# A change to a kernel

A Trainium2 kernel in raw Bass. Each change is traced through the code before it is run; then its result is given, and at the end why.

## The inputs

The reference program's inputs, by name, type and shape:

~~~text
L0_attn_x: float32 [2, 4096, 256]
L0_attn_sin: float32 [1024, 16]
L0_attn_cos: float32 [1024, 16]
L0_attn_decay: float32 [16, 2, 1]
L0_attn_Wq: float32 [256, 256]
L0_attn_Wv: float32 [256, 256]
L0_attn_Wo: float32 [256, 256]
L0_attn_Wg: float32 [256, 256]
L0_attn_ln_g: float32 [256]
L0_attn_ln_b: float32 [256]
L0_ffn_gate_W: float32 [256, 8]
L0_ffn_W1: float32 [8, 256, 512]
L0_ffn_b1: float32 [8, 512]
L0_ffn_W2: float32 [8, 512, 256]
L0_ffn_b2: float32 [8, 256]
~~~

## The kernel

This version passes the check below. Parts that the changes do not touch are left out, as marked.

~~~python
from contextlib import ExitStack
import concourse.bass as bass
from concourse import mybir
F32 = mybir.dt.float32
F16 = mybir.dt.float16
U32 = mybir.dt.uint32
I32 = mybir.dt.int32
ALU = mybir.AluOpType
ACT = mybir.ActivationFunctionType
AX_X = mybir.AxisListType.X
P = 128
D = 256
DC = D // P
E = 8
HID = 512
HC = HID // P
TOKENS = 8192
BLK = 512
NB = TOKENS // BLK
BLOCKS_PER_SEQ = 8
S = BLK // P
TILE = 256
TS = TILE // P
REGION = TOKENS + TILE
TILES = (2 * TOKENS + E * (TILE - 1)) // TILE
ROW = 528
ROWF = ROW // 2
META = 2 * D // 2
NO_TOKEN = 20000.0
WSCALE = 64.0
LN_EPS = 1e-05
W_Q, W_V, W_G, W_O = range(4)
def wait(eng, sem, value, beside=None):
    if not isinstance(value, int) or value > 0:
        if beside is not None and not isinstance(value, int):
            eng.wait_ge(*beside)
        eng.wait_ge(sem, value)
def build_attend(nc, io, keep):
# ... lines 39 to 41 left out
    with ExitStack() as ctx:
        def sb(name, shape, dt):
            return ctx.enter_context(nc.sbuf_tensor(name, shape, dt))
        def sem(name):
            return ctx.enter_context(nc.semaphore(name))
        ident = sb("ident", [P, P], F32)
        tri_ones = sb("tri_ones", [P, 2, P], F16)
        count_acc = sb("count_acc", [P, E], F16)
# ... lines 50 to 75 left out
        row = [sb(f"row_{u}", [P, S, ROWF], F32) for u in range(2)]
        x1_new = [sb(f"x1_new_{u}", [P, S * D], F32) for u in range(2)]
        x1T = sb("x1T", [P, DC * BLK], F32)
        wf32 = sb("wf32", [P, DC * HID], F32)
        bn_y = sb("bn_y", [P, S, 6], F32)
# ... lines 81 to 95 left out
        ps_a = ctx.enter_context(nc.psum_tensor("ps_a", [P, 3 * BLK], F32))
        ps_b = ctx.enter_context(nc.psum_tensor("ps_b", [P, 3 * BLK], F32))
        ps_t = ctx.enter_context(nc.psum_tensor("ps_t", [P, 2 * BLK], F32))
        vqg = [ps_a, ps_b]
        ps_n = ps_t[:, 0:E]
        yT = ps_a[:, 0:2 * BLK]
        ps_logits = ps_a[:, 2 * BLK:2 * BLK + S * E]
# ... lines 103 to 115 left out
        projected = sem("projected")
        silu_done = sem("silu_done")
        scanned = sem("scanned")
        y_done = sem("y_done")
        carried = sem("carried")
        y_by_token = sem("y_by_token")
# ... lines 122 to 135 left out
        out_projected = sem("out_projected")
        residual = sem("residual")
        x1_done = sem("x1_done")
        row_hi = sem("row_hi")
        row_lo = sem("row_lo")
        x1_by_channel = sem("x1_by_channel")
        x1T_done = sem("x1T_done")
        routed = sem("routed")
        top_done = sem("top_done")
        top_kept = sem("top_kept")
        index_done = sem("index_done")
        chosen_done = sem("chosen_done")
        onehot_done = sem("onehot_done")
        mask_done = sem("mask_done")
        summed = sem("summed")
        counted = sem("counted")
        pos_done = sem("pos_done")
        pos_read = sem("pos_read")
        picked_done = sem("picked_done")
        slots_done = sem("slots_done")
        meta_done = sem("meta_done")
        token_next = sem("token_next")
        wf_scaled = sem("wf_scaled")
        wf_hi_done = sem("wf_hi_done")
        wf_lo_done = sem("wf_lo_done")
        slots_of = sb("slots_of", [P, E], F32)
        tiles_i = sb("tiles_i", [P, E], I32)
        tiles_of = sb("tiles_of", [P, E], F32)
        tiles_to = sb("tiles_to", [P, E], F32)
        skip_rows = sb("skip_rows", [P, E], F32)
        tail_f = sb("tail_f", [P, E], F32)
        tail_i = sb("tail_i", [P, E], I32)
        NT = NB * S
        at = TS * ROWF
        blank = gate[0][:, 0:at].rearrange("p (s w) -> p s w", s=TS)
        offset_f = gate[0][:, at:at + TILES]
        total = gate[0][:, at + TILES:at + TILES + NT]
        inv = gate[0][:, at + TILES + NT:at + TILES + 2 * NT]
        behind = gate[1][:, 0:TILES * E].rearrange("p (t e) -> p t e", e=E)
        prob = gate[1][:, TILES * E:TILES * E + 2 * NT].rearrange("p (t k) -> p t k", k=2)
        skipped = yn[:, 0:TILES * E].rearrange("p (t e) -> p t e", e=E)
        dif = x1T[:, 0:NT * E].rearrange("p (t e) -> p t e", e=E)
        total_slots = sem("total_slots")
        tail_done = sem("tail_done")
        table_step = sem("table_step")
        blanked = sem("blanked")
        dif_done = sem("dif_done")
        exp_done = sem("exp_done")
        N_PAR = 12
        def pipeline(eng, step):
            for i in range(4):
                step(i // 2, i % 2, True, i >= 1, i >= 2, i >= 3)
            with eng.Fori(2, NB // 2 - 1) as j:
                for u in range(2):
                    step(j, u, True, True, True, True)
            for u in range(2):
                step(NB // 2 - 1, u, True, True, True, True)
            step(NB // 2, 0, False, True, True, True)
            step(NB // 2, 1, False, False, True, True)
            step(NB // 2 + 1, 0, False, False, False, True)
        block = ctx.enter_context(nc.Block())
        @block.sync
        def _(sp):
            def keep_x1(b, u):
                sp.dma_start(x1[:, bass.ds(b * S * D, S * D)], x1_new[u][:, :]).then_inc(x1_kept[u], 16)
            def load(j, u):
                i = 2 * j + u
                wait(sp, x_hi, i - 1)
                wait(sp, x_lo, i - 1)
                sp.dma_start(xT32[u][:, :], io["xT"][i]).then_inc(xT_in[u], 16)
                if not (isinstance(i, int) and i == 0):
                    load_tokens(i - 1, 1 - u)
            def load_tokens(b, u):
                wait(sp, x1_done, b - 1)
                sp.dma_start(x_tok[u][:, :].rearrange("p (s d) -> p s d", s=S),
                             io["x_tok"][b]).then_inc(xtok_in[u], 16)
                if not (isinstance(b, int) and b < 2):
                    keep_x1(b - 2, u)
            load(0, 0)
            for dst, src in ((lam[:, :], io["lam"]), (keep_state[:, :], io["keep_state"]),
                             (ln_gb[:, :, :], io["ln_gb"]), (ident[:, :], io["ident"]),
                             (tri_ones[:, :, :], io["tri_ones"]), (iota_e[:, :], io["iota_e"]),
                             (region_base[:, :], io["region_base"]), (token0[:, :], io["token0"]),
                             (gate_w[:, :, :], io["gate_w"]), (tile_iota[:, :], io["tile_iota"]),
                             (keep["ident16"][:, :], io["ident16"]), (keep["b1"][:, :], io["b1"])):
                sp.dma_start(dst, src).then_inc(par_in, 16)
            for i in range(1, 4):
                load(i // 2, i % 2)
            with sp.Fori(2, NB // 2) as j:
                for u in range(2):
                    load(j, u)
            load_tokens(NB - 1, 1)
            for u in range(2):
                sp.wait_ge(x1_done, NB - 1 + u)
                keep_x1(NB - 2 + u, u)
            sp.wait_ge(tail_done, 1)
            for e in range(E):
                first = sp.value_load(tail_i[0:1, e:e + 1], min_val=0, max_val=E * REGION - TILE)
                sp.dma_start(region[bass.ds(first, TILE), :].rearrange("(s p) w -> p s w", p=P),
                             blank.bitcast(F16)).then_inc(blanked, 16)
            sp.dma_start(region[E * REGION:E * REGION + TILE, :].rearrange("(s p) w -> p s w", p=P),
                         blank.bitcast(F16)).then_inc(blanked, 16)
            for u in range(2):
                sp.wait_ge(x1_kept[u], 16 * NB // 2)
            sp.wait_ge(blanked, 16 * (E + 1))
        @block.tensor
        def _(pe):
            pe.wait_ge(wa_lo_done, 2)
            def project(c, parts=(0, 1, 2)):
                for n in parts:
                    w = (W_V, W_Q, W_G)[n]
                    dst = vqg[c][:, n * BLK:(n + 1) * BLK]
                    m = 0
                    for k in range(DC):
                        for a, b in ((wa_hi, xT_hi), (wa_lo, xT_hi), (wa_hi, xT_lo)):
                            last = nc.tensor.matmul(dst, a[:, w, k, c * P:(c + 1) * P], b[:, k, :],
                                                    start=(m == 0), stop=(m == 3 * DC - 1))
                            m += 1
                if 2 in parts:
                    last.then_inc(projected, 1)
            def enter(i):
                wait(pe, x_hi, i + 1)
                wait(pe, x_lo, i + 1)
                wait(pe, y_done, 2 * i - 1)
                project(1, (0,))
            enter(0)
            project(1, (1,))
            pe.wait_ge(par_in, 16 * N_PAR)
            pe.wait_ge(set_done, 1)
            def step(j, u, now, prev, prev2, prev3):
                i = 2 * j + u
                more = now and not (isinstance(i, int) and i == NB - 1)
                if now:
                    wait(pe, silu_done, 2 * i - 1)
                    project(1, (2,))
                if prev:
                    wait(pe, y_normed, i)
                    wait(pe, residual, i - 1)
                    for c in range(DC):
                        for s in range(S):
                            last = nc.tensor.transpose(
                                ps_t[:, c * BLK + s * P:c * BLK + (s + 1) * P],
                                yn[:, s * D + c * P:s * D + (c + 1) * P], ident[:, :])
                    last.then_inc(yn_by_channel, 1)
                if now:
                    wait(pe, silu_done, 2 * i)
                    project(0, (0, 1))
                if prev3:
                    wait(pe, mask_done, i - 2)
                    wait(pe, counted, i - 3)
                    for s in range(S):
                        dst = ps_pos[:, s * E:(s + 1) * E]
                        nc.tensor.matmul(dst, tri_ones[:, 0, :], mask[:, s, :], start=True, stop=False)
                        for before in range(s):
                            nc.tensor.matmul(dst, tri_ones[:, 1, :], mask[:, before, :], start=False, stop=False)
                        last = nc.tensor.matmul(dst, tri_ones[:, 1, :], count_acc[:, :], start=False, stop=True)
                    last.then_inc(pos_done, 1)
                if now:
                    if prev3:
                        wait(pe, pos_read, i - 2)
                    project(0, (2,))
                if prev:
                    wait(pe, zlo_done, 2 * i - 1)
                    for s in range(S):
                        m = 0
                        for c in range(DC):
                            for a, b in ((z_hi, wa_hi), (z_hi, wa_lo), (z_lo, wa_hi)):
                                if s == 0 and c == 1 and m == 3:
                                    wait(pe, zhi_done, 2 * i)
                                if s == 0 and c == 1 and a is z_lo:
                                    wait(pe, zlo_done, 2 * i)
                                last = nc.tensor.matmul(ps_t[:, s * D:(s + 1) * D], a[:, c, s * P:(s + 1) * P],
                                                        b[:, W_O, c, :], start=(m == 0), stop=(m == 3 * DC - 1))
                                m += 1
                    last.then_inc(out_projected, 1)
                if now:
                    wait(pe, y_done, 2 * i + 2)
                    for s in range(S):
                        for c in range(DC):
                            last = nc.tensor.transpose(yT[:, s * D + c * P:s * D + (c + 1) * P],
                                                       y[:, c, s * P:(s + 1) * P], ident[:, :])
                    last.then_inc(y_by_token, 1)
                if more:
                    enter(i + 1)
                if prev2:
                    wait(pe, x1_done, i - 1)
                    if prev:
                        wait(pe, residual, i)
                    for c in range(DC):
                        for s in range(S):
                            last = nc.tensor.transpose(
                                ps_t[:, c * BLK + s * P:c * BLK + (s + 1) * P],
                                x1_new[u][:, s * D + c * P:s * D + (c + 1) * P], ident[:, :])
                    last.then_inc(x1_by_channel, 1)
                if more:
                    project(1, (1,))
                if prev2:
                    wait(pe, x1T_done, i - 1)
                    if now:
                        wait(pe, silu_done, 2 * i + 2)
                    if not now:
                        wait(pe, pos_read, i - 2)
                    for s in range(S):
                        for c in range(DC):
                            last = nc.tensor.matmul(ps_logits[:, s * E:(s + 1) * E],
                                                    x1T[:, c * BLK + s * P:c * BLK + (s + 1) * P],
                                                    gate_w[:, c, :], start=(c == 0), stop=(c == DC - 1))
                    last.then_inc(routed, 1)
            pipeline(pe, step)
            pe.wait_ge(counted, NB)
            nc.tensor.matmul(ps_n, tri_ones[:, 1, :], count_acc[:, :], start=True,
                             stop=True).then_inc(total_slots, 1)
        @block.vector
        def _(dve):
            v = nc.vector
            v.memset(carry[:, :], 0.0)
            v.memset(count_acc[:, :], 0.0)
            v.memset(half_pow[:, :], -0.5)
            v.memset(eps[:, :], LN_EPS)
            v.memset(minus_one[:, :], -1.0)
            v.memset(blk[:, :], float(BLK))
            v.memset(ones_e[:, :], 1.0)
            for u in range(2):
                last = v.memset(row[u][:, :, :], 0.0)
            last.then_inc(set_done, 1)
            for h in range(2):
                dve.wait_ge(wa_hi_done, h + 1)
                v.scalar_tensor_tensor(out=wa_lo[:, :, h, :], in0=wa32[h], scalar=WSCALE,
                                       in1=wa_hi[:, :, h, :], op0=ALU.mult,
                                       op1=ALU.subtract).then_inc(wa_lo_done, 1)
            dve.wait_ge(par_in, 16 * N_PAR)
            def split_x(b, u):
                wait(dve, x_hi, b + 1)
                wait(dve, projected, 2 * b)
                v.tensor_tensor(xT_lo[:, :, :], xT32[u][:, :].rearrange("p (c t) -> p c t", c=DC),
                                xT_hi[:, :, :], ALU.subtract).then_inc(x_lo, 1)
            def retain(i, u, c):
                n = 1 - c
                wait(dve, projected, 2 * i + n + 1)
                wait(dve, carried, 2 * i + n - 1)
                if n == 0:
                    wait(dve, y_by_token, i)
                v.tensor_tensor_scan(y[:, c, :], lam[:, c:c + 1].broadcast_to([P, BLK]),
                                     vqg[c][:, 0:BLK], carry[:, c:c + 1], ALU.mult,
                                     ALU.add).then_inc(scanned, 1)
                wait(dve, scanned, 2 * i + n + 1)
                v.tensor_scalar(carry[:, c:c + 1], y[:, c, BLK - 1:BLK], keep_state[:, bass.ds(i + 1, 1)], None,
                                ALU.mult).then_inc(carried, 1)
                wait(dve, carried, 2 * i + n + 1)
                v.scalar_tensor_tensor(out=y[:, c, :], in0=vqg[c][:, BLK:2 * BLK],
                                       scalar=1.0 / (WSCALE * WSCALE), in1=y[:, c, :],
                                       op0=ALU.mult, op1=ALU.mult).then_inc(y_done, 1)
            split_x(0, 0)
            def step(j, u, now, prev, prev2, prev3):
                i = 2 * j + u
                b = i - 2
                if now:
                    retain(i, u, 1)
                if prev3:
                    wait(dve, pos_done, b)
                    v.tensor_tensor(position[:, :, :], ps_pos.rearrange("p (s e) -> p s e", s=S),
                                    region_base[:, :].unsqueeze(1).broadcast_to([P, S, E]),
                                    ALU.add).then_inc(pos_read, 1)
                if prev:
                    wait(dve, silu_done, 2 * i)
                    for c in range(DC):
                        half = slice(c * BLK, (c + 1) * BLK)
                        wait(dve, affine, 2 * i - 1 + c)
                        v.tensor_tensor(yn[:, half], yn[:, half], gate[1 - u][:, half], ALU.mult).then_inc(z_done, 1)
                if prev3:
# ... lines 406 to 411 left out
                    wait(dve, picked_done, b)
                    with nc.allow_low_precision("row numbers are whole and below 2^24"):
                        v.tensor_reduce(slot[1 - u][:, :, :], picked[:, :, :, :], AX_X, ALU.add).then_inc(slots_done, 1)
                if prev:
                    wait(dve, out_projected, i - 1)
                    for c in range(DC):
# ... lines 418 to 420 left out
                if now:
                    retain(i, u, 0)
                    if not (isinstance(i, int) and i == NB - 1):
                        split_x(i + 1, 1 - u)
                if prev:
                    wait(dve, out_projected, i)
                    wait(dve, xtok_in[1 - u], 16 * (j + u))
                    t = x_tok[1 - u]
                    v.scalar_tensor_tensor(out=t[:, :], in0=ps_t[:, :], scalar=1.0 / WSCALE, in1=t[:, :],
                                           op0=ALU.mult, op1=ALU.add).then_inc(residual, 1)
                if now:
                    wait(dve, rstd_y, i)
# ... lines 433 to 439 left out
                    last.then_inc(stats_y, 1)
                if prev:
                    wait(dve, rstd_x, i - 1)
                    wait(dve, residual, i)
                    for s in range(S):
                        last = v.bn_stats(bn_x[:, s, :], t[:, s * D:(s + 1) * D])
# ... lines 446 to 449 left out
                    last.then_inc(stats_x, 1)
                if prev2:
                    rowh = row[u][:, :, :].bitcast(F16)
                    def row_low(s):
                        return v.tensor_tensor(rowh[:, s, D:2 * D], x1_new[u][:, s * D:(s + 1) * D],
                                               rowh[:, s, 0:D], ALU.subtract)
                    wait(dve, routed, b + 1)
# ... lines 457 to 486 left out
            def link(ins):
                steps[0] += 1
                ins.then_inc(table_step, 1)
                dve.wait_ge(table_step, steps[0])
# ... lines 491 to 525 left out
        def _(act):
# ... lines 527 to 529 left out
            for h in range(2):
                act.wait_ge(wa_in[h], 16)
                a.activation(wa_hi[:, :, h, :], wa32[h], ACT.Copy, scale=WSCALE).then_inc(wa_hi_done, 1)
            def split_x(b, u, loads):
                wait(act, xT_in[u], 16 * loads)
                wait(act, projected, 2 * b)
                a.activation(xT_hi[:, :, :], xT32[u][:, :].rearrange("p (c t) -> p c t", c=DC),
                             ACT.Copy).then_inc(x_hi, 1)
            split_x(0, 0, 1)
            def step(j, u, now, prev, prev2, prev3):
                i = 2 * j + u
                if now:
                    wait(act, projected, 2 * i + 1)
                    wait(act, z_done, 2 * i - 2)
                    a.activation(gate[u][:, BLK:2 * BLK], ps_b[:, 2 * BLK:3 * BLK], ACT.Silu,
                                 scale=1.0 / WSCALE).then_inc(silu_done, 1)
                if prev:
                    wait(act, yn_by_channel, i)
                    wait(act, par_in, 16 * N_PAR)
                    for c in range(DC):
                        a.activation(yn[:, c * BLK:(c + 1) * BLK], ps_t[:, c * BLK:(c + 1) * BLK], ACT.Identity,
                                     scale=ln_gb[:, 0, c:c + 1], bias=ln_gb[:, 1, c:c + 1]).then_inc(affine, 1)
                    wait(act, wf_in, 16 * i)
                    a.activation(wf32[:, :], wf32[:, :], ACT.Copy, scale=WSCALE).then_inc(wf_scaled, 1)
                    wait(act, out_projected, i - 1)
                    for c in range(DC):
                        wait(act, z_done, 2 * i - 1 + c)
                        a.activation(z_hi[:, c, :], yn[:, c * BLK:(c + 1) * BLK], ACT.Copy).then_inc(zhi_done, 1)
                    wait(act, wf_scaled, i)
                    a.activation(wf16[:, bass.ds((i - 1) * 2 * DC * HID, DC * HID)], wf32[:, :],
                                 ACT.Copy).then_inc(wf_hi_done, 1)
                if now:
                    wait(act, projected, 2 * i + 2)
                    a.activation(gate[u][:, 0:BLK], ps_a[:, 2 * BLK:3 * BLK], ACT.Silu,
                                 scale=1.0 / WSCALE).then_inc(silu_done, 1)
                    if not (isinstance(i, int) and i == NB - 1):
                        split_x(i + 1, 1 - u, j + u + 1)
                if prev2:
                    wait(act, rstd_x, i - 1)
                    wait(act, x1_by_channel, i - 3)
                    wait(act, row_lo, i - 3)
                    wait(act, x1_kept[u], 16 * (j - 1))
                    for s in range(S):
                        last = a.activation(x1_new[u][:, s * D:(s + 1) * D], x_tok[u][:, s * D:(s + 1) * D],
                                            ACT.Identity, scale=rs_x[:, 1, s:s + 1], bias=rs_x[:, 2, s:s + 1])
                    last.then_inc(x1_done, 1)
                    wait(act, x1_done, i - 1)
                    wait(act, scattered[u], 128 * (j - 1))
                    wait(act, set_done, 1)
                    a.activation(row[u][:, :, :].bitcast(F16)[:, :, 0:D],
                                 x1_new[u][:, :].rearrange("p (s d) -> p s d", s=S),
                                 ACT.Copy).then_inc(row_hi, 1)
                if prev2:
                    wait(act, x1_by_channel, i - 1)
                    wait(act, routed, i - 2)
                    a.activation(x1T[:, :], ps_t[:, :], ACT.Copy).then_inc(x1T_done, 1)
                if now:
                    wait(act, wf_lo_done, i)
                    act.dma_start(wf32[:, :], io["wf"][i]).then_inc(wf_in, 16)
                    wait(act, rstd_y, i + 1)
                    wait(act, zlo_done, 2 * i)
                    for s in range(S):
                        last = a.activation(yn[:, s * D:(s + 1) * D], yT[:, s * D:(s + 1) * D], ACT.Identity,
                                            scale=rs_y[:, 1, s:s + 1], bias=rs_y[:, 2, s:s + 1])
                    last.then_inc(y_normed, 1)
            pipeline(act, step)
            act.wait_ge(dif_done, 1)
            a.activation(dif, dif, ACT.Exp).then_inc(exp_done, 1)
        @block.gpsimd
        def _(pool):
            g = nc.gpsimd
            pool.wait_ge(par_in, 16 * N_PAR)
            pool.wait_ge(set_done, 1)
            zeros_set = (set_done, 1)
            g.tensor_copy(token[:, :], token0[:, :]).then_inc(token_next, 1)
            def rstd(mv, rs, stepped, done, n):
                g.tensor_tensor(rs[:, 2, :], mv[:, :, 0], minus_one[:, :], ALU.mult)
                g.tensor_tensor(rs[:, 0, :], mv[:, :, 1], eps[:, :], ALU.add).then_inc(stepped, 1)
                wait(pool, stepped, 2 * n + 1)
                g.tensor_tensor(rs[:, 1, :], rs[:, 0, :], half_pow[:, :], ALU.pow).then_inc(stepped, 1)
                wait(pool, stepped, 2 * n + 2)
                g.tensor_tensor(rs[:, 2, :], rs[:, 2, :], rs[:, 1, :], ALU.mult).then_inc(done, 1)
            def scatter(u, k):
                for s in range(S):
                    g.indirect_dma_start(region, bass.IndirectOffsetOnAxis(slot[u][:, k, s:s + 1], 0),
                                         row[u][:, s, :].bitcast(F16), None).then_inc(scattered[u], 16)
            def step(j, u, now, prev, prev2, prev3):
                i = 2 * j + u
                b = i - 2
                if prev3:
                    wait(pool, meta_done, b)
                    g.tensor_tensor(token[:, :], token[:, :], blk[:, :], ALU.add).then_inc(token_next, 1)
                    wait(pool, slots_done, b, beside=zeros_set)
                    wait(pool, row_lo, b, beside=zeros_set)
                    scatter(1 - u, 0)
                if prev:
                    wait(pool, wf_hi_done, i)
                    base = (i - 1) * 2 * DC * HID
                    g.tensor_tensor(wf16[:, bass.ds(base + DC * HID, DC * HID)], wf32[:, :],
                                    wf16[:, bass.ds(base, DC * HID)], ALU.subtract).then_inc(wf_lo_done, 1)
                if now:
                    wait(pool, stats_y, i + 1)
                    wait(pool, y_normed, i)
                    rstd(mv_y, rs_y, rstd_y_step, rstd_y, i)
                if prev3:
                    scatter(1 - u, 1)
                if prev:
                    wait(pool, stats_x, i)
                    wait(pool, x1_done, i - 1)
                    rstd(mv_x, rs_x, rstd_x_step, rstd_x, i - 1)
                if prev2:
                    wait(pool, chosen_done, b + 1, beside=zeros_set)
                    g.tensor_copy(m8[:, bass.ds(b * S * E, S * E)],
                                  m8_new[:, :, :].rearrange("p s e -> p (s e)")).then_inc(top_kept, 1)
                    wait(pool, row_hi, b + 1, beside=zeros_set)
                    wait(pool, token_next, b + 1, beside=zeros_set)
                    g.tensor_copy(row[u][:, :, META], token[:, :])
                    g.tensor_copy(row[u][:, :, META + 1], chosen[:, 1, :]).then_inc(meta_done, 1)
            pipeline(pool, step)
            for u in range(2):
                pool.wait_ge(scattered[u], 128 * NB // 2)
def build_experts(nc, io, keep):
# ... lines 652 to 654 left out
    WE = 4 * DC * HID
    with ExitStack() as ctx:
        def sb(name, shape, dt):
            return ctx.enter_context(nc.sbuf_tensor(name, shape, dt))
        def psum(name, shape, dt):
            return ctx.enter_context(nc.psum_tensor(name, shape, dt))
        def sem(name):
            return ctx.enter_context(nc.semaphore(name))
# ... lines 663 to 676 left out
        b2_in = sem("b2_in")
        rows_in = [sem("rows_in_0"), sem("rows_in_1")]
        scattered = [sem("y_scattered_0"), sem("y_scattered_1")]
        x_transposed = sem("x_transposed")
# ... lines 681 to 690 left out
        def pipeline(eng, step):
            for t in range(4):
                step(t // 2, t % 2, True, True)
            with eng.Fori(2, TILES // 2) as j:
                for u in range(2):
                    step(j, u, True, True)
            step(TILES // 2, 0, True, False)
            step(TILES // 2, 1, False, False)
# ... lines 699 to 701 left out
        def _(sp):
            def load(j, u):
                t = 2 * j + u
                wait(sp, x_transposed, t - 1)
                wait(sp, second_done, t - 1)
                first = sp.value_load(offset_i[0:1, bass.ds(t, 1)], min_val=0, max_val=E * REGION)
                sp.dma_start(rows[u][:, :, :].bitcast(F16),
                             region[bass.ds(first, TILE), :].rearrange("(s p) w -> p s w", p=P)
                             ).then_inc(rows_in[u], 16)
            for t in range(4):
                load(t // 2, t % 2)
            with sp.Fori(2, TILES // 2) as j:
                for u in range(2):
                    load(j, u)
            load(TILES // 2, 0)
        @block.tensor
        def _(pe):
            def transpose_rows(t, u, loads):
                wait(pe, rows_in[u], 16 * loads)
                wait(pe, x_copied, t)
                src = rows[u][:, :, :].bitcast(F16)
                for half in range(2):
                    for k in range(DC):
                        for s in range(TS):
                            at = (half * DC + k) * TILE + s * P
                            last = nc.tensor.transpose(ps_x[:, at:at + P],
                                                       src[:, s, half * D + k * P:half * D + (k + 1) * P],
                                                       ident16[:, :])
                last.then_inc(x_transposed, 1)
            transpose_rows(0, 0, 1)
            def step(j, u, now, after):
                t = 2 * j + u
                if now:
                    e = pe.value_load(expert_i[0:1, bass.ds(t, 1)], min_val=0, max_val=E - 1)
                    wait(pe, x_copied, t + 1)
                    wait(pe, relu_done, 2 * (t - 1))
                    for c in range(HC):
                        m = 0
                        for k in range(DC):
                            for wl, xl in ((0, 0), (1, 0), (0, 1)):
                                last = nc.tensor.matmul(
                                    ps_h[u][:, c * TILE:(c + 1) * TILE],
                                    wf16[:, bass.ds(e * WE + (wl * DC + k) * HID + c * P, P)],
                                    xT[u][:, (xl * DC + k) * TILE:(xl * DC + k + 1) * TILE],
                                    start=(m == 0), stop=(m == 3 * DC - 1))
                                m += 1
                        if c % 2:
                            last.then_inc(hidden, 1)
                if after:
                    transpose_rows(t + 1, 1 - u, j + u + 1)
                if not (isinstance(t, int) and t == 0):
                    e = pe.value_load(expert_i[0:1, bass.ds(t - 1, 1)], min_val=0, max_val=E - 1)
                    wait(pe, h_lo_done, t)
                    wait(pe, y_ready, t - 2)
                    for s in range(TS):
                        m = 0
                        for k in range(HC):
                            for hl, wl in ((h_hi, 0), (h_lo, 0), (h_hi, 1)):
                                last = nc.tensor.matmul(
                                    ps_y[1 - u][:, s * D:(s + 1) * D],
                                    hl[1 - u][:, k * TILE + s * P:k * TILE + (s + 1) * P],
                                    wf16[:, bass.ds(e * WE + 2 * DC * HID + (wl * HC + k) * D, D)],
                                    start=(m == 0), stop=(m == 3 * HC - 1))
                                m += 1
                    last.then_inc(projected, 1)
            pipeline(pe, step)
        @block.vector
        def _(dve):
            v = nc.vector
            def take_x(t, u):
                wait(dve, x_transposed, t + 1)
                wait(dve, hidden, 2 * (t - 1))
                v.tensor_copy(xT[u][:, :], ps_x[:, :]).then_inc(x_copied, 1)
            take_x(0, 0)
            def step(j, u, now, after):
                t = 2 * j + u
                if now:
                    wait(dve, rows_in[u], 16 * (j + 1))
                    wait(dve, dest_f_done, t - 1)
                    v.tensor_copy(token[u][:, :], rows[u][:, :, META])
                    v.tensor_scalar(is_second[u][:, :], rows[u][:, :, META + 1], expert_f[:, bass.ds(t, 1)],
                                    float(TOKENS), ALU.is_equal, ALU.mult).then_inc(second_done, 1)
                if after:
                    take_x(t + 1, 1 - u)
                if now:
                    wait(dve, h_hi_done, t + 1)
                    wait(dve, projected, t - 1)
                    v.tensor_tensor(h_lo[u][:, :], h[u][:, :], h_hi[u][:, :], ALU.subtract).then_inc(h_lo_done, 1)
                if not (isinstance(t, int) and t == 0):
                    if isinstance(t, int) and t == 1:
                        dve.wait_ge(b2_in, 16)
                    e = dve.value_load(expert_i[0:1, bass.ds(t - 1, 1)], min_val=0, max_val=E - 1)
                    wait(dve, projected, t)
                    if not (isinstance(t, int) and t < 3):
                        wait(dve, scattered[1 - u], 32 * (j + u - 1))
                    v.scalar_tensor_tensor(out=y_out[1 - u][:, :].rearrange("p (s d) -> p s d", s=TS),
                                           in0=ps_y[1 - u][:, :].rearrange("p (s d) -> p s d", s=TS),
                                           scalar=1.0 / WSCALE,
                                           in1=b2[:, bass.ds(e * D, D)].unsqueeze(1).broadcast_to([P, TS, D]),
                                           op0=ALU.mult, op1=ALU.add).then_inc(y_ready, 1)
            pipeline(dve, step)
        @block.scalar
        def _(act):
            a = nc.scalar
            act.dma_start(b2[:, :], io["b2"].partition_broadcast(P)).then_inc(b2_in, 16)
            def step(j, u, now, after):
                t = 2 * j + u
                if not now:
                    return
                e = act.value_load(expert_i[0:1, bass.ds(t, 1)], min_val=0, max_val=E - 1)
                wait(act, h_lo_done, t - 1)
                for c in range(HC):
                    if c % 2 == 0:
                        wait(act, hidden, 2 * t + c // 2 + 1)
                    last = a.activation(h[u][:, c * TILE:(c + 1) * TILE], ps_h[u][:, c * TILE:(c + 1) * TILE],
                                        ACT.Relu, scale=1.0 / WSCALE, bias=b1[:, bass.ds(e * HC + c, 1)])
                    if c % 2:
                        last.then_inc(relu_done, 1)
                wait(act, relu_done, 2 * t + 2)
                wait(act, projected, t - 1)
                a.activation(h_hi[u][:, :], h[u][:, :], ACT.Copy).then_inc(h_hi_done, 1)
            pipeline(act, step)
        @block.gpsimd
        def _(pool):
            pool.wait_ge(b2_in, 16)
            b2_set = (b2_in, 16)
            def step(j, u, now, after):
                t = 2 * j + u
                if isinstance(t, int) and t == 0:
                    return
                wait(pool, second_done, t)
                if not (isinstance(t, int) and t < 3):
                    wait(pool, scattered[1 - u], 32 * (j + u - 1))
                nc.gpsimd.tensor_tensor(dest_f[:, :], is_second[1 - u][:, :], token[1 - u][:, :],
                                        ALU.add).then_inc(dest_f_done, 1)
                wait(pool, dest_f_done, t, beside=b2_set)
                nc.gpsimd.tensor_copy(dest[1 - u][:, :], dest_f[:, :]).then_inc(dest_done, 1)
                wait(pool, dest_done, t, beside=b2_set)
                wait(pool, y_ready, t, beside=b2_set)
                for s in range(TS):
                    nc.gpsimd.indirect_dma_start(outputs, bass.IndirectOffsetOnAxis(dest[1 - u][:, s:s + 1], 0),
                                                 y_out[1 - u][:, s * D:(s + 1) * D], None,
                                                 bounds_check=2 * TOKENS - 1,
                                                 oob_is_err=False).then_inc(scattered[1 - u], 16)
            pipeline(pool, step)
            pool.wait_ge(scattered[0], 32 * (TILES // 2 + 1))
            pool.wait_ge(scattered[1], 32 * (TILES // 2))
def build_combine(nc, io, keep):
    x1, cw = keep["x1"], keep["cw"]
    y2 = io["outputs"].rearrange("(k b s p) d -> k b p s d", k=2, b=NB, p=P)
    out = io["out"].rearrange("(b s p) d -> b p s d", b=NB, p=P)
    BUFS = 4
    with ExitStack() as ctx:
        def sb(name, shape, dt):
            return ctx.enter_context(nc.sbuf_tensor(name, shape, dt))
        def sem(name):
            return ctx.enter_context(nc.semaphore(name))
        first = [sb(f"first_{u}", [P, S, D], F32) for u in range(BUFS)]
        second = [sb(f"second_{u}", [P, S, D], F32) for u in range(BUFS)]
        both = [sb(f"both_{u}", [P, S, D], F32) for u in range(BUFS)]
# ... lines 862 to 879 left out
        def pipeline(eng, step):
            for u in range(BUFS):
                step(0, u, True, u >= 1, u >= 2)
            with eng.Fori(1, NB // BUFS) as j:
                for u in range(BUFS):
                    step(j, u, True, True, True)
            step(NB // BUFS, 0, False, True, True)
            step(NB // BUFS, 1, False, False, True)
        block = ctx.enter_context(nc.Block())
        @block.sync
        def _(sp):
            def step(j, u, now, prev, prev2):
                if now:
                    wait(sp, added, BUFS * (j - 1) + u + 1)
                    sp.dma_start(first[u][:, :, :], y2[0, j * BUFS + u]).then_inc(first_in[u], 16)
                    wait(sp, summed, BUFS * (j - 1) + u + 1)
                    sp.dma_start(second[u][:, :, :], y2[1, j * BUFS + u]).then_inc(second_in[u], 16)
            pipeline(sp, step)
        @block.vector
        def _(dve):
            v = nc.vector
            v.memset(eps[:, :], LN_EPS / 4)
            v.memset(minus_one[:, :], -1.0)
            v.memset(half_pow[:, :], -0.5).then_inc(set_done, 1)
            def step(j, u, now, prev, prev2):
                i = BUFS * j + u
                w = u % 2
                if now:
                    wait(dve, rstd, i - 2)
                    wait(dve, first_in[u], 16 * (j + 1))
                    wait(dve, stored[u], 16 * j)
                    for s in range(S):
                        last = v.scalar_tensor_tensor(out=both[u][:, s, :], in0=first[u][:, s, :],
                                                      scalar=cw[:, bass.ds((i * S + s) * 2, 1)],
                                                      in1=x1[:, bass.ds((i * S + s) * D, D)],
                                                      op0=ALU.mult, op1=ALU.add)
                    last.then_inc(added, 1)
                if prev:
                    if not now:
                        wait(dve, rstd, i - 2)
                    wait(dve, bn_done, i, beside=(set_done, 1))
                    for s in range(S):
                        last = v.bn_aggr(mv[1 - w][:, s, :], bn[1 - w][:, s, :])
                    last.then_inc(stats, 1)
                if now:
                    wait(dve, added, i + 1)
                    wait(dve, weighted, i + 1)
                    v.tensor_tensor(both[u][:, :, :], both[u][:, :, :], second[u][:, :, :],
                                    ALU.add).then_inc(summed, 1)
                    wait(dve, summed, i + 1)
                    for s in range(S):
                        last = v.bn_stats(bn[w][:, s, :], both[u][:, s, :])
                    last.then_inc(bn_done, 1)
            pipeline(dve, step)
        @block.gpsimd
        def _(pool):
            g = nc.gpsimd
            pool.wait_ge(set_done, 1)
            def step(j, u, now, prev, prev2):
                i = BUFS * j + u
                if prev:
                    w = (u + 1) % 2
                    wait(pool, stats, i)
                    wait(pool, norm_done, i - 2)
                    g.tensor_tensor(rs[w][:, 2, :], mv[w][:, :, 0], minus_one[:, :], ALU.mult)
                    g.tensor_tensor(rs[w][:, 0, :], mv[w][:, :, 1], eps[:, :], ALU.add).then_inc(rstd_step, 1)
                    wait(pool, rstd_step, 2 * i - 1)
                    g.tensor_tensor(rs[w][:, 1, :], rs[w][:, 0, :], half_pow[:, :], ALU.pow).then_inc(rstd_step, 1)
                    wait(pool, rstd_step, 2 * i)
                    g.tensor_tensor(rs[w][:, 2, :], rs[w][:, 2, :], rs[w][:, 1, :], ALU.mult).then_inc(rstd, 1)
            pipeline(pool, step)
        @block.scalar
        def _(act):
            a = nc.scalar
            def step(j, u, now, prev, prev2):
                i = BUFS * j + u
                if now:
                    wait(act, second_in[u], 16 * (j + 1))
                    for s in range(S):
                        last = a.activation(second[u][:, s, :], second[u][:, s, :], ACT.Copy,
                                            scale=cw[:, bass.ds((i * S + s) * 2 + 1, 1)])
                    last.then_inc(weighted, 1)
                if prev2:
                    w, u2 = u % 2, (u + 2) % BUFS
                    wait(act, rstd, i - 1)
                    for s in range(S):
                        last = a.activation(both[u2][:, s, :], both[u2][:, s, :], ACT.Identity,
                                            scale=rs[w][:, 1, s:s + 1], bias=rs[w][:, 2, s:s + 1])
                    last.then_inc(norm_done, 1)
                    wait(act, norm_done, i - 1)
                    act.dma_start(out[i - 2], both[u2][:, :, :]).then_inc(stored[u2], 16)
            pipeline(act, step)
            for u in range(BUFS):
                act.wait_ge(stored[u], 16 * NB // BUFS)
def build(nc, io):
    io["region"] = nc.dram_tensor("region", [E * REGION + TILE, ROW], F16, kind="Internal").ap()
    io["outputs"] = nc.dram_tensor("outputs", [2 * TOKENS, D], F32, kind="Internal").ap()
    with ExitStack() as ctx:
        keep = {
            "x1": ctx.enter_context(nc.sbuf_tensor("x1", [P, NB * S * D], F32)),
            "wf16": ctx.enter_context(nc.sbuf_tensor("wf16", [P, E * 4 * DC * HID], F16)),
            "m8": ctx.enter_context(nc.sbuf_tensor("m8", [P, NB * S * E], F32)),
            "expert_f": ctx.enter_context(nc.sbuf_tensor("expert_f", [P, TILES], F32)),
            "expert_i": ctx.enter_context(nc.sbuf_tensor("expert_i", [P, TILES], I32)),
            "offset_i": ctx.enter_context(nc.sbuf_tensor("offset_i", [P, TILES], I32)),
            "ident16": ctx.enter_context(nc.sbuf_tensor("ident16", [P, P], F16)),
            "b1": ctx.enter_context(nc.sbuf_tensor("b1", [P, E * HC], F32)),
# ... lines 987 to 991 left out
def kernel(**inputs):
# ... lines 993 to 996 left out
    arrays = {
# ... lines 998 to 1007 left out
        "lam": np.repeat(inputs["L0_attn_decay"][:, 1, 0], D // 16).reshape(DC, P).T,
        "ident": np.eye(P, dtype=np.float32),
        "ident16": np.eye(P, dtype=np.float16),
        "tri_ones": np.stack([np.triu(np.ones((P, P), np.float16), 1), np.ones((P, P), np.float16)], axis=1),
        "iota_e": np.tile(np.arange(E, dtype=np.float32), (P, 1)),
        "region_base": np.tile(np.arange(E, dtype=np.float32) * REGION, (P, 1)),
        "tile_iota": np.tile(np.arange(TILES, dtype=np.float32), (P, 1)),
        "token0": (np.arange(P)[:, None] + P * np.arange(S)[None, :]).astype(np.float32),
        "keep_state": np.tile((np.arange(NB + 1) % BLOCKS_PER_SEQ != 0).astype(np.float32), (P, 1)),
# ... lines 1017 to 1019 left out
    io = {n: nc.dram_tensor(n + "_in", a.shape, mybir.dt.from_np(a.dtype), kind="ExternalInput").ap()
          for n, a in arrays.items()}
    io["out"] = nc.dram_tensor("out", [TOKENS, D], F32, kind="ExternalOutput").ap()
    build(nc, io)
    r = run_bass_kernel_spmd(nc, [{n + "_in": a for n, a in arrays.items()}], core_ids=[0])
    return r.results[0]["out"].reshape(inputs["L0_attn_x"].shape)
~~~

## The check

Each version is built for the chip and then run in the instruction-level simulator with its race detector on. The run must end, and the outputs must be finite and agree with the reference within bounds. A version can fail by a data race, a semaphore race, a deadlock, NaN or inf, wrong values, a read of memory that it has not written, or a refusal by the build. The simulator fills memory that was never written with NaN and refuses most reads of bytes that still belong to an earlier tile.

## Change 1, to the kernel above

~~~diff
--- before.py
+++ after.py
@@ -193,6 +193,8 @@
             step(NB // 2, 0, False, True, True, True)
             step(NB // 2, 1, False, False, True, True)
             step(NB // 2 + 1, 0, False, False, False, True)
+        def x1_by(now):
+            return ps_t if now else ps_b
         block = ctx.enter_context(nc.Block())
         @block.sync
         def _(sp):
@@ -262,6 +264,20 @@
             project(1, (1,))
             pe.wait_ge(par_in, 16 * N_PAR)
             pe.wait_ge(set_done, 1)
+            def transpose_x1(i, u, now):
+                wait(pe, x1_done, i - 1)
+                if now:
+                    wait(pe, residual, i)
+                else:
+                    wait(pe, y_done, 2 * NB)
+                    wait(pe, silu_done, 2 * NB)
+                    wait(pe, x1T_done, i - 2)
+                for c in range(DC):
+                    for s in range(S):
+                        last = nc.tensor.transpose(
+                            x1_by(now)[:, c * BLK + s * P:c * BLK + (s + 1) * P],
+                            x1_new[u][:, s * D + c * P:s * D + (c + 1) * P], ident[:, :])
+                last.then_inc(x1_by_channel, 1)
             def step(j, u, now, prev, prev2, prev3):
                 i = 2 * j + u
                 more = now and not (isinstance(i, int) and i == NB - 1)
@@ -280,6 +296,8 @@
                 if now:
                     wait(pe, silu_done, 2 * i)
                     project(0, (0, 1))
+                if prev2 and not now:
+                    transpose_x1(i, u, now)
                 if prev3:
                     wait(pe, mask_done, i - 2)
                     wait(pe, counted, i - 3)
@@ -317,16 +335,8 @@
                     last.then_inc(y_by_token, 1)
                 if more:
                     enter(i + 1)
-                if prev2:
-                    wait(pe, x1_done, i - 1)
-                    if prev:
-                        wait(pe, residual, i)
-                    for c in range(DC):
-                        for s in range(S):
-                            last = nc.tensor.transpose(
-                                ps_t[:, c * BLK + s * P:c * BLK + (s + 1) * P],
-                                x1_new[u][:, s * D + c * P:s * D + (c + 1) * P], ident[:, :])
-                    last.then_inc(x1_by_channel, 1)
+                if prev2 and now:
+                    transpose_x1(i, u, now)
                 if more:
                     project(1, (1,))
                 if prev2:
@@ -582,7 +592,7 @@
                 if prev2:
                     wait(act, x1_by_channel, i - 1)
                     wait(act, routed, i - 2)
-                    a.activation(x1T[:, :], ps_t[:, :], ACT.Copy).then_inc(x1T_done, 1)
+                    a.activation(x1T[:, :], x1_by(now)[:, 0:2 * BLK], ACT.Copy).then_inc(x1T_done, 1)
                 if now:
                     wait(act, wf_lo_done, i)
                     act.dma_start(wf32[:, :], io["wf"][i]).then_inc(wf_in, 16)
@@ -803,6 +813,7 @@
         @block.scalar
         def _(act):
             a = nc.scalar
+            act.wait_ge(rows_in[1], 16)
             act.dma_start(b2[:, :], io["b2"].partition_broadcast(P)).then_inc(b2_in, 16)
             def step(j, u, now, after):
                 t = 2 * j + u
~~~

### Trace

**Step 1. The diff, hunk by hunk.**
- Hunk 1 adds the Python helper `x1_by(now)`, which returns `ps_t` (2 banks) or `ps_b` (3 banks).
- Hunk 2 adds `transpose_x1(i, u, now)` on the tensor queue. It waits on `x1_done`, then on `residual` or on `y_done`, `silu_done` and `x1T_done`. It writes 1024 fp32 columns and increments `x1_by_channel`.
- Hunk 3 calls it for drain steps (`prev2 and not now`) before the `prev3` block that gives `pos_done`.
- Hunk 4 removes the inline transpose, with its waits on `x1_done` and `residual`, and calls the helper at that place for `now` steps.
- Hunk 5 makes the scalar copy into `x1T` read `x1_by(now)[:, 0:2 * BLK]`.
- Hunk 6 adds `act.wait_ge(rows_in[1], 16)` before the `b2` load in the experts part.

**Step 2. Which steps change.** `pipeline` runs i = 0..3, then j = 2..6 (i = 4..13), then i = 14 and 15, all with `now` True. It then runs i = 16 (F, T, T, T), i = 17 (F, F, T, T) and i = 18 (F, F, F, T). With `now` True and `prev2` True, `prev` is also True, so the helper emits `wait(pe, x1_done, i - 1)` and `wait(pe, residual, i)` and then the same transposes into `ps_t`, at the same place. At i = 2 that is `x1_done` 1 and `residual` 2; at i = 9 it is 8 and 9; at i = 15 it is 14 and 15. These are the removed lines exactly. Only i = 16 and i = 17 differ.

**Step 3. Are the `ps_b` banks free at i = 16?** The transposes cover columns 0..1023, which are the V and Q banks of `ps_b`. Their readers are `tensor_tensor_scan` and `scalar_tensor_tensor` in `retain(i, u, 1)`. Each block gives two `y_done` increments, so `wait(pe, y_done, 2 * NB)` asks for 32, the total over 16 blocks, and all readers are done. The third bank is read by the Silu into `gate[u][:, BLK:2 * BLK]`; `silu_done` at 32 covers that too. The last projections into `ps_b` are earlier on the same queue, and the Trainium skill's TensorE page says matmuls start and complete in program order. For i = 17, `wait(pe, x1T_done, 15)` orders the new write after the scalar read made at i = 16. The banks are safe, provided the waits can be met.

**Step 4. Can the waits at i = 16 be met? First `x1_done`.** The helper asks for `x1_done` 15. On the scalar queue the increment is under `prev2`, one per step from i = 2. Steps 2..15 give 14. The fifteenth comes from scalar step 16. What must that step pass first? Its `prev` block precedes `prev2`:
- `wait(act, yn_by_channel, 16)`: tensor step 16 gives this before the new call. Met.
- `wait(act, wf_in, 256)` and `wait(act, out_projected, 15)`: both come from earlier steps. Met.
- `wait(act, z_done, 2 * i - 1 + c)`: this asks for 31 and then 32.

**Step 5. Who gives `z_done` 31?** The vector queue gives two per `prev` step from i = 1. Steps 1..15 give 30, so 31 must come from vector step 16. There `now` is False, so `retain(i, u, 1)` is skipped. The next block is `if prev3`, whose first line is `wait(dve, pos_done, b)` with b = 14. The multiplication that increments `z_done` stands after that wait.

**Step 6. Who gives `pos_done` 14?** The tensor queue gives one per `prev3` step. `prev3` is True at i = 3, at 4..13, at 14 and at 15, which makes 13 increments. The fourteenth is at tensor step 16, at `last.then_inc(pos_done, 1)`. The earlier count agrees: at i = 3 the vector engine asks for `pos_done` 1, and tensor step 3 gives it. In the new order at i = 16, the `pos_done` matmuls stand after `if prev2 and not now: transpose_x1(i, u, now)`.

**Step 7. Closing the chain.** Tensor step 16 stops at `x1_done` 15. That needs scalar step 16 past `z_done` 31. That needs vector step 16 past `pos_done` 14. That needs tensor step 16 past its stop. This is a cycle of three engines.

Could a queue step over its wait? The PSUM page of the Trainium skill gives ScalarE and VectorE as strict FIFO, and TensorE's only reordering is to pull LDWEIGHTS ahead. A `pos_done` matmul therefore cannot pass the stopped transpose.

Could another increment fill a count? Lines are left out of the vector step (406 to 411, 418 to 420, 433 to 439, 446 to 449 and 457 to 486) and are not guessed at. The printed `pos_done` increment is on the tensor engine, which alone runs those matmuls. The printed `z_done` increment is behind the vector wait, and the `x1_done` increment is behind the scalar wait.

Before the change the tensor queue issued the `pos_done` matmuls first and waited on `x1_done` only after the `out_projected` group, so this edge did not exist.

**Step 8. Step 17, briefly.** It asks for `x1_done` 16. Scalar step 17 has no `prev` block; it needs `rstd_x` 16 from Pool step 16, which does not depend on tensor step 17. No cycle begins here, but the step is not reached.

**Step 9. The scalar read.** Hunk 5 reads `ps_b[:, 0:1024]` at i = 16 and 17 behind `wait(act, x1_by_channel, i - 1)`. These are the columns the helper writes, and ScalarE may read PSUM. Operand and order are sound.

**Step 10. The experts wait.** `rows_in[1]` reaches 16 from `load(0, 1)`, where t = 1 and both of its waits ask for 0 and are skipped. Neither that load nor the `value_load` before it needs the scalar engine. The next increment of `rows_in[1]`, at t = 3, waits for `x_transposed` 2, which the tensor engine gives only after reading that first load. The wait is met by one DMA, and no cycle arises.

**Step 11. Weighing.** The bank reuse, the read through `x1_by` and the experts wait all hold. The moved call places `x1_done` 15 ahead of the `pos_done` 14 increment on which it depends, on every schedule, at the first drain step of the attend part. No earlier step is altered, so the forecast is that the run stops at i = 16 with the tensor, scalar and vector engines waiting on each other.

Verdict before the run: it deadlocks (chance of passing: 3 in 100).

### Result

The version deadlocked.

~~~text
DeadlockException: Deadlock detected!
simulate(): machine quiescent with 9 timeline(s) still parked — deadlock:
  Core 0: ACT waits for DVE, DVE waits for PE, PE waits for ACT.
  The program has branches, so an instruction said to be still to come may never run.
  Core 0: ACT is stuck at I-2486 (Activation, kernel.py:567): z_done (Sem134) is 30 and must be >= 31. DVE I-1948 (TensorTensor, kernel.py:414) would add 1, but comes 2 instructions after I-1945, where DVE is stuck; 1 more instruction would add to it.
  Core 0: DVE is stuck at I-1945 (TensorTensor, kernel.py:406): pos_done (Sem153) is 13 and must be >= 14. PE I-1196 (Matmult, kernel.py:309) would add 1, but comes 24 instructions after I-1171, where PE is stuck; 2 more instructions would add to it.
  Core 0: PE is stuck at I-1171 (EventSemaphore, just before kernel.py:277): x1_done (Sem139) is 14 and must be >= 15. ACT I-2498 (Activation, kernel.py:583) would add 1, but comes 8 instructions after I-2486, where ACT is stuck; 1 more instruction would add to it.
  Core 0: PL is stuck at I-2928 (EventSemaphore, just before kernel.py:624): slots_done (Sem156) is 13 and must be >= 14. DVE I-1956 (TensorReduce, kernel.py:424) would add 1, but comes 6 instructions after I-1945, where DVE is stuck; 2 more instructions would add to it.
  Core 0: SP is stuck at I-138 (DMACopy, ker
~~~

## Trying a fix

Step 7's cycle matches the message: ACT needs z_done 31 and has 30, DVE needs pos_done 14 and has 13, PE needs x1_done 15 and has 14. The message is cut in its SP line. A repair must issue the pos_done group before the drain call of transpose_x1.

~~~diff
--- before.py
+++ after.py
@@ -297,6 +297,4 @@
                     wait(pe, silu_done, 2 * i)
                     project(0, (0, 1))
-                if prev2 and not now:
-                    transpose_x1(i, u, now)
                 if prev3:
                     wait(pe, mask_done, i - 2)
@@ -309,4 +307,6 @@
                         last = nc.tensor.matmul(dst, tri_ones[:, 1, :], count_acc[:, :], start=False, stop=True)
                     last.then_inc(pos_done, 1)
+                if prev2 and not now:
+                    transpose_x1(i, u, now)
                 if now:
                     if prev3:
~~~

pos_done 14 now precedes the x1_done 15 wait, so DVE can give z_done 31 and 32 and ACT can go on; ACT needs only out_projected 15, already given. At i = 17, x1_done 16 follows residual 16 through stats_x and rstd_x, which also covers the later write of ps_n. The residual risk is ps_pos, whose definition is left out: it likely shares the third bank of ps_a, clear of ps_b. Chance of passing: 90 in 100.

The patched version passed the check.

The run confirms that no cycle remains, in the simulator and not on a chip. The patch cures the fault and gives up only the lead over the `pos_done` group. "must issue" holds for i = 16 only while the vector and scalar queues keep their order; by step 8, i = 17 did not need it. "needs only `out_projected` 15" is false: scalar step 16 also waits for `yn_by_channel` 16 and `rstd_x` 15. The bank of `ps_pos` was a guess at left-out lines.

## Why change 1 failed

The rule comes from the code and the message: a wait must not precede, on its own queue, an increment it depends on. The kernel before the change was protected by the place of its inline transpose, after the `pos_done` and `out_projected` groups. By the Trainium skill's architecture page, engines synchronize only through semaphores, so a chip would hang too (not run).

The trace in hindsight. Steps 4 to 7 decided it, and they hold.

Step 7 set aside left-out vector lines (406 to 411, 418 to 420, 433 to 439, 446 to 449 and 457 to 486). For each of the three counts the message names the next producer, which stands behind a stuck instruction on its own queue, and the counts stayed short when the machine went quiescent. That settles the doubt.

The failing run stopped before the new transposes of i = 16 and 17, the scalar reads from `ps_b` and the experts part. The patched version runs all of these and passes, which agrees with steps 3, 8, 9 and 10 in the simulator. At i = 16 its call still stands ahead of the `out_projected` group. At i = 17, where `prev` is False, it comes after the `pos_done` group, as in the kernel before the change.

To carry over. When an edit puts a wait ahead of an increment on one engine's queue, trace the awaited increment back through the other engines, to see whether it needs an increment the wait now precedes. In a pipeline, do this with the flags of each step, the drain steps included.
